# A change to a kernel

A Trainium2 kernel in raw Bass. Each change is traced through the code before it is run; then its result is given, and at the end why.

## The inputs

From the reference program:

~~~python
kernel_name = 'mk_hybrid_d1_jaxref_r8_85aea2'
~~~

The reference program's inputs, by name, type and shape:

~~~text
L0_attn_a_x: float32 [1, 2048, 256]
L0_attn_a_Wq: float32 [256, 256]
L0_attn_a_Wk: float32 [256, 256]
L0_attn_a_Wv: float32 [256, 256]
L0_attn_a_Wo: float32 [256, 256]
L0_attn_a_bo: float32 [256]
L0_attn_b_wq_w: float32 [256, 256]
L0_attn_b_wq_b: float32 [256]
L0_attn_b_wk_w: float32 [256, 256]
L0_attn_b_wk_b: float32 [256]
L0_attn_b_wkl_w: float32 [256, 64]
L0_attn_b_wkl_b: float32 [64]
L0_attn_b_wv_w: float32 [256, 256]
L0_attn_b_wv_b: float32 [256]
L0_attn_b_wvl_w: float32 [256, 64]
L0_attn_b_wvl_b: float32 [64]
L0_attn_b_upk_w: float32 [16, 64, 16]
L0_attn_b_upk_b: float32 [16, 16]
L0_attn_b_upv_w: float32 [16, 64, 16]
L0_attn_b_upv_b: float32 [16, 16]
L0_attn_b_wo_w: float32 [256, 256]
L0_attn_b_wo_b: float32 [256]
L0_ffn_gate_w: float32 [64, 256]
L0_ffn_gu_w: float32 [64, 128, 256]
L0_ffn_dp_w: float32 [64, 256, 64]
L0_ffn_sh_gate_w: float32 [64, 256]
L0_ffn_sh_up_w: float32 [64, 256]
L0_ffn_sh_down_w: float32 [256, 64]
L0_ffn_sh_gate1_w: float32 [1, 256]
~~~

## The kernel

This version passes the check below. Parts that the changes do not touch are left out, as marked.

~~~python
from contextlib import ExitStack
import numpy as np
import concourse.bass as bass
from concourse import mybir
F32 = mybir.dt.float32
F32R = mybir.dt.float32r
BF16 = mybir.dt.bfloat16
F16 = mybir.dt.float16
I32 = mybir.dt.int32
U32 = mybir.dt.uint32
ALU = mybir.AluOpType
ACT = mybir.ActivationFunctionType
AX = mybir.AxisListType
P = 128
S = 2048
E = 256
T = S // P
KC = E // P
QB = 512
NB = S // QB
TPB = QB // P
# ... lines 22 to 27 left out
Q_PLACES, K_PLACES = (slice(0, 2), slice(2, 3)), (slice(0, 3, 2), slice(1, 2))
TERMS = 3
HALF = P // 2
ROW_BIAS = TERMS * D
ROW_MAX = [ROW_BIAS + 2, ROW_BIAS]
# ... lines 33 to 42 stand in the diff
EI = 64
TOPK = 8
GC = NEXP + 2
# ... lines 46 to 55 left out
NRING, NOUT, NBUF, NFETCH = 5, 2, 2, 3
# ... lines 57 to 61 left out
EARLY = 4
# ... lines 63 to 68 left out
W_OFF, NWB = {}, 0
# ... lines 70 to 72 left out
NWA = W_OFF["kl"]
# ... lines 74 to 96 left out
def core_plan():
    SIGNAL, ROWS_BACK, LOAD, CYCLE = 45, 2600, 12000, 2.3
# ... lines 99 to 110 left out
    for g, b in BLOCKS:
        contexts.append(("ctx", g, b))
        if g == G - 1:
# ... lines 114 to 118 left out
    issue = pe = dve = act = pool = 0.0
    mode = None
    began, ended = [0.0, 0.0], [0.0, 0.0]
# ... lines 122 to 128 stand in the diff
        return QB - P * max(0, j - TPB * b)
    def ready(item):
        kind, g = item[0], item[1]
        bank = max_bank_free[uses % NMAX]
        if kind == "max":
            return max(bank, loaded[g]) if g in loaded else None
        if kind == "turn":
            return max(bank, reduced[item[1:]]) if item[1:] in reduced else None
# ... lines 137 to 148 left out
        if (item[4], 1) not in exps:
# ... lines 150 to 162 left out
    while any(at[k] < len(s) for k, s in enumerate(streams)):
        best = None
        for k, s in enumerate(streams):
            if at[k] < len(s):
                when = ready(s[at[k]])
                if when is not None:
                    same = mode == "halves" and s[at[k]][0] in ("max", "qk")
# ... lines 170 to 173 left out
        item = streams[k][at[k]]
# ... lines 175 to 177 left out
        mode = "halves" if kind in ("max", "qk") else kind
        if kind == "max":
            _, g, b, number = item
# ... lines 181 to 186 left out
            dve += 152 + QB / 0.96
            max_bank_free[uses % NMAX] = dve + 50
            uses += 1
            if number == len(bank_items(b)) - 1:
                dve += 300
                reduced[g, b] = dve + 50
        elif kind == "turn":
            issue = pe = whole(start + TURN)
            dve = max(dve, pe + SIGNAL) + 600
# ... lines 196 to 203 stand in the diff
            max_bank_free[uses % NMAX] = dve + 50
            uses += 1
            if g == G - 1:
                contexts_at["ctx", item[2]] = dve + 50
        elif kind == "turn_ctx":
# ... lines 209 to 211 left out
            max_bank_free[uses % NMAX] = dve + 50
# ... lines 213 to 221 left out
        elif kind == "qk":
            _, g, b, j, p, e = item
# ... lines 224 to 228 left out
            exp_bank_free[scored % 2] = act + 50
            scored += 1
            exps[e, p] = act + 50
# ... lines 232 to 239 stand in the diff
            pe = whole(start + 136 + 4 * n / CYCLE)
            issue = start + 500
            products[e] = pe + SIGNAL
            if j == TPB * (b + 1) - 1:
                act = max(act, pe + SIGNAL) + 600
                summed[g, b] = pv_bank_free = act + 50
                plan.append(("out", g, b))
# ... lines 247 to 251 left out
def expert_plan():
    LAND, STORED, LOADED, SIGNAL, BEHIND = 2.4, 3.2, 6.0, 0.15, 2.5
# ... lines 254 to 357 left out
        for k, (engine, items) in enumerate(streams):
# ... lines 359 to 367 left out
        engine, items = streams[k]
        item = items[at[k]]
# ... lines 370 to 375 left out
def build(nc, A, parts="afbf"):
# ... lines 377 to 379 left out
    with ctx:
        def sem(name):
            return ctx.enter_context(nc.semaphore(name))
        def tile(name, shape, dt=F32, stack=ctx):
            return stack.enter_context(nc.sbuf_tensor(f"{name}_t", shape, dt))
        exp_banks = [ctx.enter_context(nc.psum_tensor(f"exp_banks{i}", [P, 2, QB], F32)) for i in range(2)]
        late_banks = [ctx.enter_context(nc.psum_tensor(f"late_banks{i}", [P, 2, QB], F32)) for i in range(2)]
        max_banks = [late_banks[i // 2][:, i % 2, :] for i in range(NMAX)]
# ... lines 388 to 405 left out
        chunk_max = tile("chunk_max", [P, NB, GH, TPB, NCHUNK])
        attend = ExitStack()
# ... lines 408 to 456 stand in the diff
        neg_hi = tile("neg_hi", [GH * TPB, 2, P], F32R, core)
        neg_lo = tile("neg_lo", [GH * TPB, 2, P], F32R, core)
        sums = tile("sums", [P, 2, QB], F32, core)
        inv_den = tile("inv_den", [P, 2, TPB * GH], F32, core)
        core.close()
        attend.close()
        moe = ExitStack()
        weights = tile("weights", [P, NEXP * EW], F32, moe)
        temps = ExitStack()
# ... lines 466 to 489 left out
        places = tile("places", [P, 2], F32, temps)
        diagonal = tile("diagonal", [P, 2, P], F32, temps)
        earlier = tile("earlier", [NEXP, NEXP], F32, temps)
# ... lines 493 to 519 left out
        x_in = [sem(f"x_in{b}") for b in range(NB)]
# ... lines 521 to 535 left out
        xn_done = sem("xn_done")
        product = sem("product")
        hi_done = sem("hi_done")
# ... lines 539 to 546 stand in the diff
        chunks_set = sem("chunks_set")
        neg_high = sem("neg_high")
        neg_in = sem("neg_in")
        qk_product = sem("qk_product")
# ... lines 551 to 564 left out
        rows_out = sem("rows_out")
        routed = sem("routed")
# ... lines 567 to 613 left out
        def count_units(sem_of, count):
            for _ in range(count):
                freed_count[sem_of] += 1
                freed.append((sem_of, freed_count[sem_of]))
# ... lines 618 to 640 left out
        def wait_all_freed(engine, u):
            for of in (bank_free, bank_eased):
                if any(sem_of is of for sem_of, _ in freed[0:u]):
                    engine.wait_ge(of, max(count for sem_of, count in freed[0:u] if sem_of is of))
# ... lines 645 to 649 left out
        for layer in range(2):
# ... lines 651 to 655 left out
        for item in plan:
# ... lines 657 to 659 left out
        def sq_exp(layer, g, b, j, p):
            return layer * SQ + sq_of["qk", g, b, j, p, e_of[0, g, b, j]]
        mu_of = {}
        for item in plan:
            if item[0] in ("max", "turn", "ctx", "turn_ctx", "project"):
                mu_of[item] = len(mu_of)
        MU = len(mu_of)
# ... lines 667 to 670 left out
        FRESH_LOADS, LOADS = (4, 2), (6, 4)
# ... lines 672 to 683 left out
        def fetches_of(f, n):
            return f * (PAIRS + OTHER_FROM) + n + min(n, OTHER_FROM)
        def ring_uses(m):
# ... lines 687 to 694 stand in the diff
            uses = [32 * c for c in ([0] * max(NSTAGE) if layer == 0 else
                                     [len(range(i, NB * len(STAGED), NSTAGE[0])) for i in range(max(NSTAGE))])]
            for n in range(NB * len(STAGED)):
                place, name = n // len(STAGED), STAGED[n % len(STAGED)]
                stage = n % NSTAGE[layer]
                parts_of[layer, name, place] = stage, uses[stage]
                uses[stage] += 32
            if layer == 0:
                parts_out = [uses]
            else:
                parts_out.append(uses)
        def bias_col(name, m=0, rows=slice(0, P)):
            return bias_cols[rows, bias_of_col[name] + m:bias_of_col[name] + m + 1]
        def project_bias(layer, name):
            return None if layer == 0 else bias_col("q" if name[0] == "Q" else "upk", int(name[1]))
        block = ctx.enter_context(nc.Block())
        def experts_dma(sp, f, last, store):
            def load_weights(c):
                cols = slice(W_SPLITS[c] * EW, W_SPLITS[c + 1] * EW)
                sp.dma_start(weights[:, cols], A["experts"][:, cols]).then_inc(weights_in[c], 16)
            sp.dma_start(g_raw, A["router"]).then_inc(g_in, 16)
            sp.dma_start(sh_weights, A["experts"][:, NEXP * EW:(NEXP + 1) * EW]).then_inc(shared_in, 16)
            sp.wait_ge(max_free, (f + 1) * MU)
            load_weights(0)
            for i, b in enumerate(order_of["f", f]):
                sp.wait_ge(xn_done, T * norm_of["f", f] + (i + 1) * TPB)
                sp.dma_start(token_rows[f][b * QB:(b + 1) * QB, :].rearrange("(t p) e -> p t e", p=P),
# ... lines 722 to 730 stand in the diff
                if n == LAST_LOAD:
                    sp.wait_ge(weights_done, 2 * f + 1)
                    load_weights(EARLY + 2)
# ... lines 734 to 737 left out
            if last:
                for i, b in enumerate(MIDDLE):
# ... lines 740 to 742 left out
        def _(sp):
# ... lines 744 to 750 left out
            for b in range(NB):
                sp.dma_start(x[:, b * TPB:(b + 1) * TPB, :], block_of(A["x"], b)).then_inc(x_in[b], 16)
                if b == 0:
                    sp.dma_start(w_raw[:, 0:NWA], A["w_a"]).then_inc(w_in, 16)
# ... lines 755 to 763 left out
            for i, part in enumerate((slope_hi, slope_lo)):
                sp.dma_start(slope_parts[i, :, :].rearrange("h (k c) -> h k c", k=P // H),
                             part[:, :].bitcast(F32)).then_inc(const_out, 16)
            def attention(kind, layer):
# ... lines 768 to 770 left out
                    load_bias_rows(sp)
                    sp.dma_start(w_post_raw[:, :], A["w_b_post"]).then_inc(wpost_in, 16)
                def load_fresh(s):
# ... lines 774 to 783 stand in the diff
                        row = hh * HALF
                        for operand, rows in ((Qp[s], q_rows), (Kp[s], k_rows)):
                            of_half = rows[features, :, cols].rearrange("(p h d) r s -> h (d r) p s", p=2, h=2)[hh]
                            sp.dma_start(operand[row:row + ROW_BIAS, :, cols].bitcast(F32), of_half).then_inc(done, 16)
                        if layer == 0:
                            heads = slice(GH * g + 2 * hh, GH * g + 2 * hh + 2)
                            sp.dma_start(Kp[s][row + ROW_BIAS:row + ROW_BIAS + 2, :, cols].bitcast(F32),
# ... lines 791 to 797 stand in the diff
                        stage, _ = parts_of[layer, name, place]
# ... lines 799 to 805 stand in the diff
                            sp.dma_start(to, copies).then_inc(part_out[stage], 16)
# ... lines 807 to 832 stand in the diff
                else:
                    experts_dma(sp, n, (kind, n) == phases[-1], store)
            sp.wait_ge(x_out, 16 * NB)
        pool_norms = {3 * NG: (0, 1), 3 * NG + 38: (2,)}
        def inverse_std(pool, n, place):
            if n < len(phases):
                b = order_of[phases[n]][place]
                tiles = slice(b * TPB, (b + 1) * TPB)
                pool.wait_ge(aggr_done, n * T + (place + 1) * TPB)
                pool.tensor_scalar(var_eps[:, tiles], mean_var[:, tiles, 1], EPS, None, ALU.add).then_inc(eps_done, 1)
                pool.wait_ge(eps_done, n * NB + place + 1)
                pool.tensor_tensor(rstd[:, tiles], var_eps[:, tiles], minus_half[:, :].broadcast_to([P, TPB]), ALU.pow)\
                    .then_inc(rstd_done, 1)
        def experts_pool(pool, f):
            pool.wait_ge(max_free, (f + 1) * MU)
# ... lines 848 to 875 left out
            pool.wait_ge(rows_out, 16 * NB * (f + 1))
            pool.wait_ge(shared_gated, NSHARED * (f + 1))
            for m in range(GATHERS):
# ... lines 879 to 887 left out
                before = m - NRING
                if 0 <= before < 2 * NG:
                    pool.wait_ge(tile_turned, f * 2 * NG + before + 1)
                elif before >= 0:
                    pool.wait_ge(combined, f * 2 * NG + before - 2 * NG + 1)
# ... lines 893 to 904 left out
        def _(pool):
# ... lines 906 to 924 left out
            def attention(kind, layer):
# ... lines 926 to 946 left out
                pool.memset(values[:, :, :, D:2 * D], 0.0).then_inc(values_set, 1)
                pool.wait_ge(values_set, 2 * layer + 1)
                pool.memset(values[:, :, :, D:D + 1], 1.0).then_inc(values_set, 1)
                if layer == 0:
                    for a in range(2):
                        for to in range(2):
                            rows, of = slice(to * HALF, (to + 1) * HALF), slice(a * HALF, (a + 1) * HALF)
                            pool.wait_ge(ident_ready, 2 + 4 * a + 2 * to)
                            pool.tensor_copy(ident16[rows, a, :], ident[of, :]).then_inc(ident_ready, 1)
                            pool.wait_ge(ident_ready, 3 + 4 * a + 2 * to)
                            pool.tensor_copy(cut16[rows, a, :], cut[of, :]).then_inc(ident_ready, 1)
# ... lines 958 to 968 left out
                for item in plan:
                    if item[0] == "pv" and item[3] >= TPB * item[2]:
                        _, g, b, j, _ = item
                        e, off = e_of[layer, g, b, j], P * (j - TPB * b)
                        triangle = probs[:, e % NP, :, off:off + P]
                        pool.wait_ge(exp_done, sq_exp(layer, g, b, j, 1) + 1)
# ... lines 975 to 984 left out
        def experts_act(act, f):
            for i in range(KC * NB):
# ... lines 987 to 989 left out
                act.activation(plain_xT[:, k, b * QB:(b + 1) * QB], BANK[u % NBANK], ACT.Copy).then_inc(bank_eased, 1)
            act.wait_ge(logits_out, NB * (f + 1))
# ... lines 992 to 1004 left out
            for n in range(NSHARED):
# ... lines 1006 to 1009 left out
                for side in range(2):
                    rows = slice(side * EI, (side + 1) * EI)
                    act.activation(ring[rows, n % 2, :], BANK[n % 2][EI:P, 0:PW], ACT.Copy).then_inc(shared_up, 1)
# ... lines 1013 to 1021 left out
            for kind, n in scalar_plan:
                if kind == "fetch":
# ... lines 1024 to 1030 left out
                    if j % 2 == 0:
                        _, experts = nc.values_load_multi_w_load_instructions(
# ... lines 1033 to 1040 left out
                elif kind == "store":
# ... lines 1042 to 1048 left out
                    act.activation(tokensT[:, 0:KC * SLOTS].rearrange("p (k s) -> p k s", k=KC)[:, :, at * P:(at + 1) * P],
                                   turn_bank(n).rearrange("p (k c) -> p k c", k=KC),
                                   ACT.Copy).then_inc(tile_stored, 1)
# ... lines 1052 to 1056 left out
                elif kind == "out":
# ... lines 1058 to 1061 left out
                    act.activation(outs[:, out % NOUT, :, :].rearrange("p b (s c) -> p s b c", s=2),
                                   down_banks(n).rearrange("p s (b c) -> p s b c", b=2), ACT.Copy).then_inc(out_ready, 1)
        @block.scalar
        def _(act):
            def high_part(u, dst, bias=None, rows=slice(0, P)):
                act.wait_ge(product, u + 1)
                bank = BANK[u % NBANK][rows, :]
                if bias is None:
                    act.activation(dst, bank, ACT.Copy).then_inc(hi_done, 1)
                else:
                    act.activation(dst, bank, ACT.Identity, bias=bias).then_inc(hi_done, 1)
            def plain_part(u, dst, bias=None, rows=slice(0, P)):
                act.wait_ge(product, u + 1)
                bank = BANK[u % NBANK][rows, :]
                if bias is None:
                    act.activation(dst, bank, ACT.Copy).then_inc(bank_eased, 1)
                else:
                    act.activation(dst, bank, ACT.Identity, bias=bias).then_inc(bank_eased, 1)
            def attention(kind, layer):
# ... lines 1081 to 1083 left out
                for step, place in SEQUENCE[layer]:
                    if step == "turn":
# ... lines 1086 to 1091 left out
                        if layer == 0 and place == 0:
                            act.wait_ge(consts_in, 32)
                            act.activation(slope_hi[:, :], slope_raw[:, :], ACT.Copy).then_inc(slopes_ready, 1)
                        continue
                    for name, _ in PROJECT[layer]:
                        if name == "V":
                            continue
                        u = unit_of[layer, name, place]
                        if name in STAGED:
# ... lines 1101 to 1107 stand in the diff
                        else:
                            rows = LAT_OF[name]
# ... lines 1110 to 1115 stand in the diff
                        e = e_of[layer, g, b, j]
                        off = P * max(0, j - TPB * b)
                        sq = layer * SQ + sq_of[item]
                        act.wait_ge(qk_product, sq + 1)
                        if e >= NP:
                            act.wait_ge(pv_done, e - NP + 1)
                        act.activation(probs[:, e % NP, 2 * p:2 * p + 2, off:QB], exp_banks[sq % 2][:, :, off:QB],
                                       ACT.Exp, scale=D ** -0.5).then_inc(exp_done, 1)
                    elif item[0] == "out":
                        _, g, b = item
                        n = block_no(layer, g, b)
                        act.wait_ge(pv_done, e_of[layer, g, b, TPB * (b + 1) - 1] + 1)
                        if n % (G * NB) >= 2:
                            before = BLOCKS[BLOCKS.index((g, b)) - 2]
                            act.wait_ge(max_product, layer * MU + mu_of["ctx", before[0], before[1]] + 1)
                        act.activation(sums[:, n % 2, :], pv_banks[n % NPV][:, :], ACT.Copy).then_inc(sums_out, 1)
# ... lines 1132 to 1138 stand in the diff
                    attention(kind, n)
                else:
                    experts_act(act, n)
        def experts_pe(pe, f, turn, bank_of):
            phase = ("f", f)
            def router(i):
                b, bank = order_of[phase][i], BANK[i]
                wait_freed(pe, route_turn[f] + KC * (i + 1) - 1)
                for t in range(TPB):
                    for k in range(KC):
                        cols = slice((b * TPB + t) * P, (b * TPB + t + 1) * P)
                        last = pe.matmul(bank[:, t * GC:(t + 1) * GC], plain_xT[:, k, cols], g_raw[:, k * GC:(k + 1) * GC],
                                         start=k == 0, stop=k == KC - 1)
                last.then_inc(routed, 1)
# ... lines 1153 to 1160 left out
            def shared_gate_up(n):
                at = f * NSHARED + n
                if n == 0:
                    pe.wait_ge(shared_in, 16 * (f + 1))
                    pe.wait_ge(logits_out, NB * (f + 1))
# ... lines 1166 to 1243 left out
            for kind, n in tensor_plan:
# ... lines 1245 to 1259 left out
                elif kind == "gate_up":
# ... lines 1261 to 1271 left out
                    if j % 2 == 0:
                        _, starts = nc.values_load_multi_w_load_instructions(
# ... lines 1274 to 1304 left out
        def _(pe):
# ... lines 1306 to 1309 left out
            def three_passes(out, stationary, moving, chunks, start=True, stop=True):
                order = [(k, a, c) for k in range(chunks) for a, c in ((0, 0), (0, 1), (1, 0))]
# ... lines 1312 to 1326 left out
            def project_split(place):
# ... lines 1328 to 1330 left out
                for name, _ in PROJECT[0]:
# ... lines 1332 to 1334 left out
                    if name == "V":
                        for pair in range(2):
                            token_pair(bank_of(u + pair), pair, lambda a, k, t: xT[:, place % 2, a, k, t * P:(t + 1) * P],
                                       lambda c, k: weight((w_hi, w_lo)[c], w, k, slice(0, E)), KC).then_inc(product, 1)
# ... lines 1339 to 1376 left out
            def token_pair(bank, pair, stationary, moving, chunks):
                for t in range(2):
                    last = three_passes(bank[:, t * E:(t + 1) * E], lambda a, k: stationary(a, k, 2 * pair + t),
                                        moving, chunks)
                return last
            def max_bank(n):
                if n >= NMAX:
                    pe.wait_ge(max_free, n - NMAX + 1)
                return max_banks[n % NMAX]
            def attention(kind, layer):
# ... lines 1387 to 1394 left out
                        project_plain(place)
                wait_all_freed(pe, core_unit[layer])
# ... lines 1397 to 1415 stand in the diff
                        for p, r, c in parts:
                            begin, end = end, end + part_width(b, r, c)
                            t, rows = b * TPB + r, slice(hh * HALF, hh * HALF + (ROW_BIAS + 2 if layer == 0 else ROW_BIAS))
                            last = pe.matmul(bank[:, begin:end], Qp[s][rows, p, t * P:(t + 1) * P],
                                             Kp[s][rows, p, c * QB:c * QB + end - begin], start=True, stop=c < b)
                            if c == b:
                                rows = slice(hh * HALF, (hh + 1) * HALF)
# ... lines 1423 to 1426 left out
                    elif item[0] == "turn":
                        _, g, b = item
                        n = block_no(layer, g, b)
                        bank = max_bank(layer * MU + mu_of[item])
                        pe.wait_ge(neg_done, n + 1)
                        pe.transpose(bank[0:GH * TPB, 0:P], neg_max[:, n % 2, :, :].rearrange("p h t -> p (h t)"),
                                     ident[:, :]).then_inc(max_product, 1)
                    elif item[0] == "qk":
                        _, g, b, j, p, _ = item
# ... lines 1436 to 1447 left out
                        last.then_inc(qk_product, 1)
                    elif item[0] == "pv":
                        _, g, b, j, _ = item
# ... lines 1451 to 1455 left out
                        pe.wait_ge(exp_done, sq_exp(layer, g, b, j, 1) + 1)
# ... lines 1457 to 1463 left out
                    elif item[0] == "ctx":
                        _, g, b = item
# ... lines 1466 to 1471 left out
                    elif item[0] == "turn_ctx":
                        _, b, k = item
                        bank = max_bank(layer * MU + mu_of[item])
                        pe.wait_ge(max_free, layer * MU + mu_of["ctx", G - 1, b] + 1)
# ... lines 1476 to 1479 left out
                    elif item[0] == "project":
                        i = item[1]
# ... lines 1482 to 1488 stand in the diff
            for kind, n in phases:
                if kind != "f":
# ... lines 1491 to 1493 left out
        def experts_dve(dve, f, statistics, normalise, projection):
            phase = ("f", f)
            def logits_of(i):
                b = order_of[phase][i]
                dve.wait_ge(routed, NB * f + i + 1)
# ... lines 1499 to 1512 left out
            def exponents():
                dve.wait_ge(top_done, HT * (2 * f + 2))
                for h in range(2):
                    tiles = slice(HALVES[h].start, HALVES[h].stop)
                    dve.tensor_tensor(route[h][:, :, :], logits[:, tiles, 0:NEXP],
                                      top[:, tiles, 0:1].broadcast_to([P, HT, NEXP]), ALU.subtract).then_inc(soft_step, 1)
            def counted(h):
# ... lines 1520 to 1530 left out
                dve.tensor_tensor(spare[:, :], tally[:, :], block_rows[:, :], ALU.subtract).then_inc(count_step, 1)
# ... lines 1532 to 1571 left out
            def block_table(h, sums):
# ... lines 1573 to 1575 left out
                dve.tensor_reduce(places[:, 0:1], past[:, 0, :], AX.X, ALU.add).then_inc(place_step, 1)
                dve.tensor_tensor(past[:, 1, :], sums[:, NEXP:2 * NEXP], past[:, 0, :], ALU.mult).then_inc(place_step, 1)
                dve.wait_ge(place_step, step + 3)
                dve.tensor_reduce(places[:, 1:2], past[:, 1, :], AX.X, ALU.add).then_inc(place_step, 1)
# ... lines 1580 to 1584 left out
                for c in range(2):
                    dve.wait_ge(place_step, step + 5 + c)
                    dve.tensor_scalar(diagonal[:, c, :], ident[:, :], places[:, c:c + 1], None, ALU.mult).then_inc(place_step, 1)
# ... lines 1588 to 1620 left out
            dve.wait_ge(logits_out, NB * f + 2)
# ... lines 1622 to 1625 left out
            dve.wait_ge(logits_out, NB * (f + 1))
# ... lines 1627 to 1673 left out
            for kind, n in vector_plan:
# ... lines 1675 to 1692 left out
                elif kind == "other":
# ... lines 1694 to 1699 left out
                    if j % 2 == 0:
                        _, experts = nc.values_load_multi_w_load_instructions(
# ... lines 1702 to 1744 left out
        def _(dve):
# ... lines 1746 to 1754 left out
            def normalise(phase, b):
                n = norm_of.get(phase, -1) + 1
                if n < len(phases):
                    dve.wait_ge(rstd_done, n * NB + order_of[phases[n]].index(b) + 1)
                    xn = xn_route if phases[n][0] == "f" else xn_project
                    for t in range(b * TPB, (b + 1) * TPB):
                        dve.tensor_scalar(xn[:, t, :], x[:, t, :], mean_var[:, t, 0:1], rstd[:, t:t + 1],
                                          ALU.subtract, ALU.mult).then_inc(xn_done, 1)
            def low_part(u, hi_no, lo, hi, bias=None, rows=slice(0, P)):
                dve.wait_ge(hi_done, hi_no + 1)
                bank = BANK[u % NBANK][rows, :]
                if bias is None:
                    dve.tensor_tensor(lo, bank, hi.bitcast(F32), ALU.subtract).then_inc(bank_free, 1)
                else:
                    dve.scalar_tensor_tensor(out=lo, in0=bank, scalar=bias, in1=hi.bitcast(F32),
                                             op0=ALU.add, op1=ALU.subtract).then_inc(bank_free, 1)
            def project_steps(layer):
                for step, place in SEQUENCE[layer]:
                    if step == "turn":
                        u, n = unit_of[layer, "T", place], hi_of[layer, "T", place]
                        for k in range(KC if layer == 0 else 0):
                            low_part(u + k, n + k, xT[:, place % 2, 1, k, :], xT[:, place % 2, 0, k, :])
                            yield
                        continue
                    for name, _ in PROJECT[layer]:
# ... lines 1780 to 1786 stand in the diff
                            for pair in range(2):
                                dve.wait_ge(product, u + pair + 1)
                                for t in range(2):
                                    bank = BANK[(u + pair) % NBANK][:, t * E:(t + 1) * E].rearrange("p (h d) -> p h d", h=H)
                                    tile_no = order_of["ab"[layer], layer][place] * TPB + 2 * pair + t
                                    dst = values[:, tile_no, :, 0:D]
# ... lines 1793 to 1799 left out
            def attention(kind, layer, projection):
# ... lines 1801 to 1807 left out
                begun = set()
                for item in plan:
                    if item[0] == "max":
                        _, g, b, number = item
                        bn = block_no(layer, g, b)
                        mu = layer * MU + mu_of[item]
# ... lines 1814 to 1822 stand in the diff
                        if parts[0][1:] == parts[-1][1:]:
                            _, r, c = parts[0]
                            n = len(parts) * part_width(b, r, c)
                            p = slice(2 * parts[0][0] + hh, 2 * parts[-1][0] + hh + 1, 2)
# ... lines 1827 to 1833 left out
                        op.then_inc(max_free, 1)
                        if number == len(bank_items(b)) - 1:
                            dve.wait_ge(max_free, mu + 1)
# ... lines 1837 to 1841 left out
                            dve.tensor_reduce(neg_max[:, slot, :, :].rearrange("q h (u l) -> q h u l", l=2), rows,
                                              AX.X, ALU.max, negate=True).then_inc(neg_done, 1)
                    elif item[0] == "turn":
                        _, g, b = item
                        n = block_no(layer, g, b)
                        mu = layer * MU + mu_of[item]
                        bank = max_banks[mu % NMAX][0:GH * TPB, 0:P]
                        dve.wait_ge(max_product, mu + 1)
# ... lines 1850 to 1853 left out
                        dve.tensor_tensor(neg_lo[:, n % 2, :], bank, neg_hi[:, n % 2, :].bitcast(F32), ALU.subtract)\
                            .then_inc(max_free, 1)
                    elif item[0] == "ctx":
                        _, g, b = item
                        n = block_no(layer, g, b)
                        mu = layer * MU + mu_of[item]
                        dve.wait_ge(max_product, mu + 1)
                        if n >= 2:
                            dve.wait_ge(inv_done, n - 1)
                        bank = max_banks[mu % NMAX][:, :].rearrange("p (t r) -> p t r", r=2 * D)
# ... lines 1864 to 1867 left out
                        dve.tensor_tensor(out.rearrange("p t (h d) -> p t h d", h=GH),
                                          bank[:, :, 0:D].rearrange("p (t h) d -> p t h d", h=GH),
# ... lines 1870 to 1880 stand in the diff
                        dve.wait_ge(max_product, mu + 1)
                        dve.wait_ge(bias_added, layer + 1)
                        pair = x[:, 2 * i:2 * i + 2, :]
                        dve.tensor_tensor(pair, max_banks[mu % NMAX][:, :].rearrange("p (t e) -> p t e", t=2), pair, ALU.add)\
                            .then_inc(max_free, 1)
                        if i % 2:
                            dve.wait_ge(max_free, mu + 1)
                            statistics(phase, i // 2)
                            normalise(phase, i // 2)
            for b in range(NB):
# ... lines 1891 to 1948 left out
~~~

## The check

Each version is built for the chip and then run in the instruction-level simulator with its race detector on. The run must end, and the outputs must be finite and agree with the reference within bounds. A version can fail by a data race, a semaphore race, a deadlock, NaN or inf, wrong values, a read of memory that it has not written, or a refusal by the build. The simulator fills memory that was never written with NaN and refuses most reads of bytes that still belong to an earlier tile.

## Change 1, to the kernel above

~~~diff
--- before.py
+++ after.py
@@ -33,10 +33,14 @@
 GH = 4
 G = H // GH
 UP, DOWN = list(range(NB)), list(range(NB))[::-1]
-BLOCKS = [(g, b) for g in range(G) for b in (UP if g < G - 1 else DOWN)]
+BLOCKS = [(0, 0), (1, 0), (0, 1), (1, 1), (0, 2), (0, 3), (1, 2), (1, 3),
+          (2, 3), (2, 2), (3, 3), (3, 2), (2, 1), (3, 1), (2, 0), (3, 0)]
+LAST_OF = {g: [b for of, b in BLOCKS if of == g][-1] for g in range(G)}
+LATE_LOADS = ({2: (0, 3), 3: (1, 3)}, {})
+NEXT_LOADS = {6: 2, 8: 3}
 NP = 3
 FILL = 256
-NSTAGE, NSTAGE_HEAD = (8, 6), 4
+NSTAGE = (8, 6)
 NMAX, NPV = 3, 1
 NCHUNK = 6
 NEXP = 64
@@ -122,7 +126,7 @@
     max_bank_free = [0.0] * NMAX
     exp_bank_free = [0.0] * 2
     uses = scored = 0
-    reduced, turned, loaded, scored_group = {}, {}, {0: 0.0, 1: 0.0}, {}
+    reduced, turned, loaded = {}, {}, {0: 0.0, 1: 0.0}
     exps, products, summed, contexts_at = {}, {}, {}, {}
     pv_bank_free = 0.0
     def width(b, j):
@@ -196,8 +200,6 @@
             max_bank_free[uses % NMAX] = dve + 50
             uses += 1
             turned[item[1:]] = dve + ROWS_BACK
-            if item[2] == NB - 2 and 1 <= g < G - 1:
-                loaded[g + 1] = max(turned[item[1:]], scored_group.get(g - 1, dve)) + LOAD
         elif kind == "ctx":
             issue = pe = whole(start + CTX)
             dve = max(dve, pe + SIGNAL) + 720
@@ -232,8 +234,8 @@
             if p == 1 and j >= TPB * b:
                 pool = max(pool, act + 50) + 740
                 exps[e, p] = pool + 50
-            if p == 1 and j == T - 1:
-                scored_group[g] = pe
+            if p == 1 and g < 2 and (b, j) == (LAST_OF[g], T - 1):
+                loaded[g + 2] = pe + LOAD
         elif kind == "pv":
             _, g, b, j, e = item
             n = width(b, j)
@@ -408,49 +410,54 @@
         values = tile("values", [P, T, H, 2 * D], F32, attend)
         w_post = tile("w_post", [P, 2, KC, E], F32R, attend)
         bias_rows = tile("bias_rows", [P, 3, E], F32, attend)
-        plain = ExitStack()
-        tile("plain_head", [P, KC, S], F32, plain)
-        plain_xT = tile("plain_xT", [P, KC, S], F32, plain)
-        plain.close()
         routing = ExitStack()
-        tile("routing_head", [P, 2 * KC, S], F32, routing)
+        tile("routing_head", [P, KC, S], F32, routing)
         xn_route = tile("xn_route", [P, T, E], F32, routing)
+        plain_xT = tile("plain_xT", [P, KC, S], F32, routing)
         row_keys = [tile("row_keys0", [P, HT, NEXP], F32, routing)]
         route = [tile("route0", [P, HT, NEXP], F32, routing)]
         routing.close()
         pre = ExitStack()
+        tile("first_queries", [P, 2, S], F32R, pre)
         xn_project = tile("xn_project", [P, T, E], F32, pre)
+        tile("first_operands", [P, 2, 2, S], F32R, pre)
         whole = ExitStack()
         xT_whole = tile("xT_whole", [P, 2, KC, QB], F32, whole)
         whole.close()
         xT = tile("xT", [P, 2, 2, KC, QB], F32R, pre)
-        tile("operands", [P, 2 * KC, S], F32R, pre)
-        mid = tile("mid", [P, 2, KC, QB], F32, pre)
-        tile("mid_rest", [P, 2, KC, QB], F32, pre)
-        part_hi = [tile(f"part_hi{i}", [P, QB], F32R, pre) for i in range(NSTAGE_HEAD)]
-        part_lo = [tile(f"part_lo{i}", [P, QB], F32R, pre) for i in range(NSTAGE_HEAD)]
+        tile("first_keys", [P, 2, S], F32R, pre)
         w_raw = tile("w_raw", [P, NWB], F32, pre)
-        w_hi = tile("w_hi", [P, NWB], F32R, pre)
-        w_lo = tile("w_lo", [P, NWB], F32R, pre)
-        lat = tile("lat", [P, QB], F32, pre)
-        tile("lat_rest", [P, QB], F32, pre)
+        part_hi, part_lo = ([], []), ([], [])
+        def stages(layer, count, stack):
+            for _ in range(count):
+                i = len(part_hi[layer])
+                part_hi[layer].append(tile(f"part_hi{layer}{i}", [P, QB], F32R, stack))
+                part_lo[layer].append(tile(f"part_lo{layer}{i}", [P, QB], F32R, stack))
+        unsplit = ExitStack()
+        stages(1, NSTAGE[1] // 2, unsplit)
+        unsplit.close()
+        w_hi = tile("w_hi", [P, NWA], F32R, pre)
+        w_lo = tile("w_lo", [P, NWA], F32R, pre)
         w_post_raw = tile("w_post_raw", [P, KC * E], F32, pre)
+        second = ExitStack()
+        lat = tile("lat", [P, QB], F32, second)
+        mid = tile("mid", [P, 2, KC, QB], F32, second)
+        stages(1, NSTAGE[1] - NSTAGE[1] // 2, second)
+        second.close()
         cut = tile("cut", [P, P], F32, pre)
         slope_raw = tile("slope_raw", [P, S * H // P], F32, pre)
         slope_hi = tile("slope_hi", [P, S * H // P], F32R, pre)
         slope_lo = tile("slope_lo", [P, S * H // P], F32R, pre)
         fill = tile("fill", [S // FILL, FILL], F32R, pre)
-        for i in range(NSTAGE_HEAD, max(NSTAGE)):
-            part_hi.append(tile(f"part_hi{i}", [P, QB], F32R, pre))
-            part_lo.append(tile(f"part_lo{i}", [P, QB], F32R, pre))
+        stages(0, NSTAGE[0], pre)
         pre.close()
         core = ExitStack()
         Qp, Kp = [None, None], [None, None]
         Qp[1] = tile("Qp1", [P, 2, S], F32R, core)
         context = tile("context", [P, T, E], F32, core)
         Qp[0] = tile("Qp0", [P, 2, S], F32R, core)
-        contextT = tile("contextT", [P, 2, KC, S], F32R, core)
-        Kp[0] = contextT[:, 0, :, :]
+        Kp[0] = tile("Kp0", [P, 2, S], F32R, core)
+        contextT = tile("contextT", [P, 2, 2, KC, QB], F32R, core)
         Kp[1] = tile("Kp1", [P, 2, S], F32R, core)
         probs = tile("probs", [P, NP, GH, QB], F32, core)
         neg_max = tile("neg_max", [P, 2, GH, TPB], F32, core)
@@ -539,8 +546,9 @@
         bank_free = sem("bank_free")
         bank_eased = sem("bank_eased")
         part_out = [sem(f"part_out{i}") for i in range(max(NSTAGE))]
+        fresh_in = [sem(f"fresh_in{i}") for i in range(2)]
         ops_in = [sem(f"ops_in{i}") for i in range(2)]
-        first_in = [sem(f"first_in{b}") for b in range(NB)]
+        first_in = [[sem(f"first_in{g}{b}") for b in range(NB)] for g in range(2)]
         max_product = sem("max_product")
         max_free = sem("max_free")
         neg_done = sem("neg_done")
@@ -687,8 +695,6 @@
             return m // NRING
         def ring_base(f, slot):
             return f * len(range(slot, GATHERS, NRING))
-        def turned(t, part, order=UP):
-            return lambda i: t[:, part, i % KC, order[i // KC] * QB:(order[i // KC] + 1) * QB]
         LAT_OF = {"VL": slice(0, DL), "KL": slice(DL, 2 * DL)}
         parts_of = {}
         for layer in range(2):
@@ -722,9 +728,9 @@
                              xn_route[:, b * TPB:(b + 1) * TPB, :]).then_inc(rows_out, 16)
             for c in range(1, EARLY):
                 load_weights(c)
+            sp.wait_ge(rows_out, 16 * NB * (f + 1))
+            load_weights(EARLY)
             sp.wait_ge(shared_product, NSHARED * (f + 1))
-            load_weights(EARLY)
-            sp.wait_ge(rows_out, 16 * NB * (f + 1))
             load_weights(EARLY + 1)
             for n in range(PAIRS):
                 h, j = half_of(n)
@@ -774,10 +780,10 @@
                     ones_in = one_rows.rearrange("r (o s) -> r o s", o=1).broadcast_to([2, 2, S])
                     for row in (0, HALF):
                         sp.dma_start(Kp[s][row + ROW_MAX[layer]:row + ROW_MAX[layer] + 2, :, :].bitcast(F32), ones_in)\
-                            .then_inc(ops_in[s], 16)
+                            .then_inc(fresh_in[s], 16)
                         if layer == 0:
                             sp.dma_start(Qp[s][row + ROW_BIAS:row + ROW_BIAS + 2, :, :].bitcast(F32), ones_in)\
-                                .then_inc(ops_in[s], 16)
+                                .then_inc(fresh_in[s], 16)
                 def load_group(g, cols, done):
                     s, features = g % 2, slice(GH * D * g, GH * D * (g + 1))
                     for hh in range(2):
@@ -791,7 +797,10 @@
                                          slope_parts[:, heads, cols]).then_inc(done, 16)
                 if layer == 0:
                     sp.wait_ge(const_out, 16 * (2 + 2))
+                def load_block(g, b):
+                    load_group(g, slice(b * QB, (b + 1) * QB), first_in[g][b])
                 load_fresh(0)
+                load_fresh(1)
                 for place in range(NB):
                     b = order_of[kind, layer][place]
                     for name in [name for name, _ in PROJECT[layer] if name in STAGED]:
@@ -799,7 +808,7 @@
                         wait_freed(sp, unit_of[layer, name, place])
                         dst, places = (q_rows, Q_PLACES) if name[0] == "Q" else (k_rows, K_PLACES)
                         m = int(name[1])
-                        for part, place_of in zip((part_hi, part_lo), places):
+                        for part, place_of in zip((part_hi[layer], part_lo[layer]), places):
                             to = dst[m * P:(m + 1) * P, place_of, b * QB:(b + 1) * QB]
                             copies = part[stage][:, :].bitcast(F32).rearrange("p (r s) -> p r s", r=1)\
                                 .broadcast_to([P, to.shape[1], QB])
@@ -807,26 +816,29 @@
                     for name in ("Q0", "K0"):
                         stage, before = parts_of[layer, name, place]
                         sp.wait_ge(part_out[stage], before + 32)
-                    load_group(0, slice(b * QB, (b + 1) * QB), first_in[b])
+                    for g in range(2):
+                        if (g, b) not in LATE_LOADS[layer].values():
+                            load_block(g, b)
                 sp.wait_ge(product, core_unit[layer])
                 wait_all_freed(sp, core_unit[layer])
-                for g, b in BLOCKS:
+                for i, (g, b) in enumerate(BLOCKS):
                     n = block_no(layer, g, b)
                     s = g % 2
+                    if i in LATE_LOADS[layer]:
+                        load_block(*LATE_LOADS[layer][i])
                     sp.wait_ge(max_free, layer * MU + mu_of["turn", g, b] + 1)
                     for p in range(2):
                         for r, rows in ((ROW_MAX[layer], neg_hi), (ROW_MAX[layer] + 1, neg_lo)):
                             sp.dma_start(Qp[s][r:r + HALF + 1:HALF, p, b * QB:(b + 1) * QB].bitcast(F32),
                                          rows[8 * p:8 * p + 8, n % 2, :].bitcast(F32)).then_inc(neg_in, 16)
                     sp.wait_ge(neg_in, 64 * (n + 1))
-                    if (g, b) == (0, 1):
-                        for stage in range(NSTAGE[layer]):
-                            sp.wait_ge(part_out[stage], parts_out[layer][stage])
-                        load_fresh(1)
-                        load_group(1, slice(0, S), ops_in[1])
-                    if b == NB - 2 and 1 <= g < G - 1:
-                        sp.wait_ge(qk_product, sq_exp(layer, g - 1, NB - 1, T - 1, 1) + 1)
-                        load_group(g + 1, slice(0, S), ops_in[s ^ 1])
+                    if i in NEXT_LOADS:
+                        of = NEXT_LOADS[i]
+                        if of == 2:
+                            for stage in range(NSTAGE[layer]):
+                                sp.wait_ge(part_out[stage], parts_out[layer][stage])
+                        sp.wait_ge(qk_product, sq_exp(layer, of - 2, LAST_OF[of - 2], T - 1, 1) + 1)
+                        load_group(of, slice(0, S), ops_in[of % 2])
             for kind, n in phases:
                 if kind != "f":
                     attention(kind, n)
@@ -1101,7 +1113,7 @@
                             stage, before = parts_of[layer, name, place]
                             if before:
                                 act.wait_ge(part_out[stage], before)
-                            high_part(u, part_hi[stage][:, :], project_bias(layer, name))
+                            high_part(u, part_hi[layer][stage][:, :], project_bias(layer, name))
                         elif name in ("VM", "KM"):
                             for m in range(2):
                                 plain_part(u + m, mid[:, "KV".index(name[0]), m, :], bias_col(name[0].lower(), m))
@@ -1110,6 +1122,8 @@
                             plain_part(u, lat[rows, :], bias_col(name[0].lower() + "l", 0, rows), rows)
                 act.wait_ge(product, core_unit[layer])
                 wait_all_freed(act, core_unit[layer])
+                for stage in range(NSTAGE[layer]):
+                    act.wait_ge(part_out[stage], parts_out[layer][stage])
                 for item in plan:
                     if item[0] == "qk":
                         _, g, b, j, p, _ = item
@@ -1132,7 +1146,7 @@
                     elif item[0] == "turn_ctx":
                         mu = layer * MU + mu_of[item]
                         act.wait_ge(max_product, mu + 1)
-                        act.activation(turned(contextT, 0)(item[1] * KC + item[2]), max_banks[mu % NMAX][:, :], ACT.Copy)\
+                        act.activation(contextT[:, item[1] % 2, 0, item[2], :], max_banks[mu % NMAX][:, :], ACT.Copy)\
                             .then_inc(ctx_high, 1)
             for kind, n in phases:
                 if kind != "f":
@@ -1397,19 +1411,19 @@
                 pe.wait_ge(ident_ready, 10)
                 pe.wait_ge(values_set, 2 * layer + 2)
                 begun = set()
-                def before(s):
-                    return sum(FRESH_LOADS[i] + (s + 1) * LOADS[i] for i in range(layer))
                 for item in plan:
                     if item[0] == "max":
                         _, g, b, number = item
                         s = g % 2
                         if g not in begun:
                             begun.add(g)
-                            count = FRESH_LOADS[layer] + LOADS[layer] * (g // 2 + s)
-                            pe.wait_ge(ops_in[s], 16 * (before(s) + count))
-                        if g == 0 and (g, b) not in begun:
+                            if g < 2:
+                                pe.wait_ge(fresh_in[s], 16 * sum(FRESH_LOADS[0:layer + 1]))
+                            else:
+                                pe.wait_ge(ops_in[s], 16 * sum(LOADS[0:layer + 1]))
+                        if g < 2 and (g, b) not in begun:
                             begun.add((g, b))
-                            pe.wait_ge(first_in[b], 16 * sum(LOADS[0:layer + 1]))
+                            pe.wait_ge(first_in[g][b], 16 * sum(LOADS[0:layer + 1]))
                         hh, parts = bank_items(b)[number]
                         bank = max_bank(layer * MU + mu_of[item])
                         end = 0
@@ -1482,7 +1496,7 @@
                         bank = max_bank(layer * MU + mu_of[item])
                         pe.wait_ge(max_free, layer * MU + mu_of["turn_ctx", 2 * i // TPB, KC - 1] + 1)
                         pe.wait_ge(wpost_split, 2 * (layer + 1))
-                        token_pair(bank, i, lambda a, k, t: contextT[:, a, k, t * P:(t + 1) * P],
+                        token_pair(bank, i, lambda a, k, t: contextT[:, t // TPB % 2, a, k, t % TPB * P:(t % TPB + 1) * P],
                                    lambda c, k: w_post[:, c, k, :], KC).then_inc(max_product, 1)
                 pe.wait_ge(max_free, (layer + 1) * MU)
             pe.wait_ge(ident_ready, 1)
@@ -1780,7 +1794,7 @@
                         u, n = unit_of[layer, name, place], hi_of[layer, name, place]
                         if name in STAGED:
                             stage, _ = parts_of[layer, name, place]
-                            low_part(u, n, part_lo[stage][:, :], part_hi[stage][:, :], project_bias(layer, name))
+                            low_part(u, n, part_lo[layer][stage][:, :], part_hi[layer][stage][:, :], project_bias(layer, name))
                             yield
                         elif name == "V":
                             dve.wait_ge(bias_in, 16 * (layer + 1))
@@ -1814,9 +1828,9 @@
                         slot = bn % 2
                         if bn not in begun:
                             begun.add(bn)
-                            if bn >= NB:
-                                before = max(n for n in range(bn) if BLOCKS[n % len(BLOCKS)][1] == b)
-                                dve.wait_ge(neg_done, before + 1)
+                            earlier = [n for n in range(bn) if BLOCKS[n % len(BLOCKS)][1] == b]
+                            if earlier:
+                                dve.wait_ge(neg_done, earlier[-1] + 1)
                         bank = max_banks[mu % NMAX]
                         hh, parts = bank_items(b)[number]
                         dve.wait_ge(max_product, mu + 1)
@@ -1870,11 +1884,10 @@
                                           inv.broadcast_to([P, TPB, GH, D]), ALU.mult).then_inc(max_free, 1)
                     elif item[0] == "turn_ctx":
                         _, b, k = item
-                        i = b * KC + k
                         mu = layer * MU + mu_of[item]
                         dve.wait_ge(ctx_high, layer * KC * NB + DOWN.index(b) * KC + k + 1)
-                        dve.tensor_tensor(turned(contextT, 1)(i), max_banks[mu % NMAX][:, :],
-                                          turned(contextT, 0)(i).bitcast(F32), ALU.subtract).then_inc(max_free, 1)
+                        dve.tensor_tensor(contextT[:, b % 2, 1, k, :], max_banks[mu % NMAX][:, :],
+                                          contextT[:, b % 2, 0, k, :].bitcast(F32), ALU.subtract).then_inc(max_free, 1)
                     elif item[0] == "project":
                         i = item[1]
                         mu = layer * MU + mu_of[item]
~~~

### Trace

1. The diff, in order:
 - `BLOCKS` interleaves the groups; `LAST_OF`, `LATE_LOADS` and `NEXT_LOADS` are new; `NSTAGE_HEAD` goes.
 - `core_plan`: `loaded[g + 2]` is set at the last qk of groups 0 and 1.
 - SBUF: `plain_xT`, `xn_route`, `xn_project`, `xT`, the stages, `lat`, `mid` and `contextT` move; `w_hi` and `w_lo` shrink to NWA.
 - Semaphores: `fresh_in[2]` and `first_in[2][NB]`.
 - `experts_dma`: `load_weights(EARLY)` now follows the `rows_out` wait and precedes the `shared_product` wait.
 - SP attention: both fresh loads come early, then per-block loads for groups 0 and 1, then late and next loads.
 - ACT: part buffers per layer, a new `part_out` wait, two context slots.
 - PE: waits on `fresh_in`, `ops_in` and `first_in`. DVE: `neg_done` by the latest earlier block of the same b; `contextT` indexing.

2. Do the semaphore counts agree? `load_fresh` in layer 0 gives two rows times two DMAs, 4; in layer 1 it gives 2. These match `FRESH_LOADS = (4, 2)`. `load_group` gives per half Q, K and in layer 0 slopes: 6, then 4, as in `LOADS`. `first_in[g][b]` receives 96 in layer 0 and reaches 160 in layer 1; `ops_in[s]` receives the same, since only group 2 uses s=0 and only group 3 uses s=1. Each wait asks for the full total, so no partial DMA count passes.

3. Does every block get loaded before use? In layer 0, places (0,3) and (1,3) are skipped and loaded at i=2 and i=3; their scores are at i=5 and i=7. In layer 1 the dict is empty, so all eight load up front. Groups 0 and 1 need features 0 to 127, exactly m=0, and SP waits `before + 32` for Q0 and K0 of the place. Group 2 needs m=1; the loop over `part_out[stage]` precedes it.

4. Can SP and PE wait on each other? At i=6 SP waits the last qk of (0,3), i=5, then loads group 2 for i=8. At i=8 it waits the qk of (1,3), i=7, and loads group 3 for i=10. The planner makes `max` of groups 2 and 3 ready only once `loaded[g]` exists, hence after that qk on PE. The stream construction is in lines left out, so how far `max` may run before a `turn` is not visible; printed lines show no cycle.

5. Slot reuse: is `contextT[:, b % 2]` overwritten early? Last-group blocks run 3, 2, 1, 0. Block 1 reuses slot 1 of block 3. ACT waits `max_product` at `mu + 1` of the turn; the projects of block 3 increment the same counter and, if planned earlier, hold smaller mu. The Trainium skill's TensorE page states that matmuls complete in program order, so that count includes those reads, provided the omitted context stream lists project before the turn two blocks on. DVE's `DOWN.index(b)` still fits the order.

6. The layout. With D=16 (3D+4 rows fit in HALF=64) and H=16, `pre`, `core` and `routing` share one start. `Qp1` meets `first_queries` (16 KiB), `context` meets `xn_project`, `Qp0` and `Kp0` meet `first_operands`, `contextT` meets `xT`, `Kp1` meets `first_keys`. The operands loaded while projections run therefore touch only reserved bytes. `probs` starts at `w_raw`; ACT's added `part_out` waits hold it back until stage stores have read. `NWB` is not printed, so the later tiles cannot be placed exactly.

7. `xn_route` and `context` now have the same offset and shape. DVE writes `xn_route` tile t of block b after `max_product` of the project of b, and the turns that read `context` of b precede it on PE. Each block lands on its own dead rows.

8. Now the expert weights. `moe` starts where `attend` starts: `values` 32768 bytes, `w_post` 4096, `bias_rows` 3072, so `routing` starts at 39936 if nothing omitted lies between. `routing_head` ends at 56320, `xn_route` is 56320 to 72704, `plain_xT` 72704 to 89088. Before the change those two were exchanged.

9. Which chunk covers which? `W_SPLITS` is left out, but the old waits show it: EARLY waited only for `shared_product`, the last reader of `plain_xT`, and EARLY+1 also for `rows_out`, the reader of `xn_route`. With the tiles exchanged, EARLY falls on `xn_route`, which is just what the exchanged waits assume.

10. Who reads `xn_route`? The SP stores to `token_rows`, counted by `rows_out`; and the PE turns that make `plain_xT`, since `act.activation(plain_xT[:, k, ...], BANK[u % NBANK]` copies transposed banks and normalise gives phase "f" only `xn_route`. The transpose line itself is left out, but no other printed tile holds that input.

11. Does SP know those turns have ended before `load_weights(EARLY)`? Its waits from the start of `experts_dma` are `max_free` at `(f + 1) * MU`, `xn_done` per block and `rows_out` at `16 * NB * (f + 1)`. `max_free` belongs to the attention; `xn_done` means that DVE has written; `rows_out` means that the DMAs have read. None is incremented after a route turn. Formerly every overwrite of `xn_route` sat behind `shared_product`, which follows the router and all turns on PE. That wait now comes after the load.

12. Could the order follow indirectly? The last `xn_done` comes from the DVE, which needs no route turn. PE starts these turns only after `pe.wait_ge(max_free, (layer + 1) * MU)`, so PE and SP leave the same gate side by side. Chunks 1 to 3 sit ahead in SP's queue, which delays the transfer, but the DMA page says that nothing orders DMAs across the engines, and queue delay is no order against PE at all. The pair, PE read of `xn_route` and DMA write of `weights`, stays unordered.

13. EARLY+1 over `plain_xT` still follows `shared_product`, after router and shared products, so that side closes.

14. Weighing: counts, loads and the two context slots hold in the printed lines. The exchanged weight loads leave the transposes' reads of `xn_route` without an order against the DMA that overwrites them. The forecast is a data race there; the remaining doubt is the omitted transpose line and whether the detector judges by order or by actual overlap, as timing would usually keep them apart.

Verdict before the run: it fails with a data race (chance of passing: 35 in 100).

### Result

The version failed with a data race.

~~~text
RaceCondition: Single-core race (core 0)
WRITE(weights_t) without proper synchronization with prior op READ(xn_route_t) which is PE instruction #2905, but this WRITE is only synchronized with PE instructions through #2864. The current op is SDMA packets on HWDGE queue of SP (qSPDynamicHW) engines 0,1,2,3,4,5,6,7,8,9,10,11,12,13,14,15 (#187 on engine 0).
Prior Instruction I-15439 :  PE Matmult wait:S[bank_free]>=31 out=[dt.float32@late_banks1_set:[[1024, 128], [1, 128]]] in=[dt.float32@ident_t_set:[[128, 128], [1, 128]], dt.float32@xn_route_t_set:[[4096, 128], [1, 128]]] start_tensor_calc=True stop_tensor_calc=True is_transpose=True tile_size=(128, 128) tile_position=(0, 0) 
Current Instruction I-316 :  SP DMACopy wait:S[rows_out]>=64 out=[dt.float32@weights_t_set+13824:[[24576, 128], [1, 4224]]] in=[dt.float32@in_experts_set+13824:[[24960, 128], [1, 4224]]] queue=qSPDynamicHW mode=Copy oob_is_err=True cce_op=AluOpType.bypass single_packet=False ant_dge_precooked=True  update:S[weights_in4]+=16
~~~

## Trying a fix

Step 11 found this. I-316, the 4224-column load at weights_t+13824 signalling weights_in4, is `load_weights(EARLY)`: it waits for rows_out>=64. I-15439 is PE's transpose reading xn_route_t, unordered beyond PE #2864. The moved `shared_product` wait must precede this load, keeping `rows_out`.

~~~diff
--- before.py
+++ after.py
@@ -730,6 +730,6 @@
                 load_weights(c)
             sp.wait_ge(rows_out, 16 * NB * (f + 1))
+            sp.wait_ge(shared_product, NSHARED * (f + 1))
             load_weights(EARLY)
-            sp.wait_ge(shared_product, NSHARED * (f + 1))
             load_weights(EARLY + 1)
             for n in range(PAIRS):
~~~

`shared_gate_up` waits for all logits, and PE issues it after the router and its transposes, so `shared_product` covers their reads. `rows_out` still covers the row stores. Both waits already stood before EARLY+1, so no new wait cycle or count appears. The remaining risk is a fault this race hid: a later weight chunk, or the early `load_fresh(1)` in layer 1 writing over expert tiles, whose gates are left out. Chance of passing: 71 in 100.

The patched version passed the check.

The pass confirms that this load needed a wait reaching past the PE transposes; the patched version was not run on a chip. The patch cures the race but orders more than needed: `shared_product` also waits for the shared experts' matmuls, whereas `routed` at `NB * (f + 1)` already follows the route turns. The patch gives up placing `load_weights(EARLY)` before the `shared_product` wait. No other printed load needs mending.

## Why change 1 failed

The Trainium skill's overview gives the rule: engines synchronize only through semaphores. A DMA's overwrite must therefore be ordered, by one wait or a chain of them, after every other engine's read of the old bytes, and the store count covers the DMA reads alone. The first kernel kept both `EARLY` and `EARLY + 1` behind `shared_product`, which follows the router and its turns on PE. A chip is exposed too, since the DMA could overwrite rows not yet transposed; not run.

The trace in hindsight. The forecast was right. Step 11 decided it: of the waits it lists, "None is incremented after a route turn". Steps 8 to 10 found the tile and the chunk, and step 12 ruled out an indirect order. Step 8 rested on no omitted tile lying between, which the line numbers bear out; step 9 rested on the unseen `W_SPLITS`, and step 10 on an unseen transpose line. The message settles 9 and 10 and fits 8: the load fills bytes 55296 to 72192 of `weights`, and `xn_route` starts at 56320. It also settles the doubt in step 14: the report argues from synchronization. The unseen streams behind steps 4 and 5 stayed unproved by the trace; the patched version kept those lines and passed.

To carry over. When a change moves tiles under a later tile and reorders the loads over them, list every reader of the old bytes on every engine, here the PE transposes beside the DMA stores, and check that the waits before each load, directly or through a chain, cover them all.
